# A change to a kernel

A Trainium2 kernel in Tile for eight cores. Each change is traced through the code before it is run; then its result is given, and at the end why.

## The inputs

From the reference program:

~~~python
kernel_name = 'mk_prb_d1_jaxref_r8_91c94c'
~~~

The reference program's inputs, by name, type and shape, before any split over the cores:

~~~text
L0_attn_x: bfloat16 [8, 512, 128]
L0_attn_Wq: bfloat16 [128, 512]
L0_attn_Wk: bfloat16 [128, 512]
L0_attn_Wv: bfloat16 [128, 512]
L0_attn_Wa: bfloat16 [128, 512]
L0_attn_ba: bfloat16 [512]
L0_attn_Wo: bfloat16 [512, 128]
L0_attn_gamma: bfloat16 [128]
L0_attn_beta: bfloat16 [128]
L0_ffn_Wqkv: bfloat16 [6, 128, 3072]
L0_ffn_q_scale: bfloat16 [6, 64]
L0_ffn_k_scale: bfloat16 [6, 64]
L0_ffn_Wo: bfloat16 [6, 1024, 128]
L0_ffn_ln_g: bfloat16 [6, 128]
L0_ffn_ln_b: bfloat16 [6, 128]
L0_ffn_W1: bfloat16 [6, 128, 682]
L0_ffn_b1: bfloat16 [6, 682]
L0_ffn_W2: bfloat16 [6, 341, 128]
L0_ffn_b2: bfloat16 [6, 128]
~~~

## The kernel

This version passes the check below.

~~~python
import numpy as np
import ml_dtypes
from concourse import mybir
import concourse.bass as bass
F32 = mybir.dt.float32
BF = mybir.dt.bfloat16
ALU = mybir.AluOpType
ACT = mybir.ActivationFunctionType
AX = mybir.AxisListType
NEG = -1e30
NL = 6
ACTB = 2
FOFF = 400
C = 256
bf = ml_dtypes.bfloat16
def input_shard_spec():
    return {"L0_attn_x": (("core_a", "core_b", "hbm"), None, None)}
def _consts():
    P = np.arange(128)
    cols = {}
    parts = []
    n = 0
    def put(name, arr):
        nonlocal n
        a = np.zeros((128, arr.shape[1]), np.float32)
        a[: arr.shape[0]] = arr
        cols[name] = (n, arr.shape[1])
        parts.append(a)
        n += arr.shape[1]
    put("ident", np.eye(128))
    put("cen", np.eye(128) - 1.0 / 128)
    put("mean", np.full((128, 128), 1.0 / 128))
    nq = np.zeros((128, 4, 128))
    for p in P:
        for g in range(4):
            nq[p, g, 4 * g + p // 32] = 1
    put("nq", nq.reshape(128, 512))
    sel = np.zeros((16, 4, 128))
    for g in range(4):
        for a in range(4):
            sel[4 * g + a, g, 32 * a : 32 * a + 32] = 1
    put("sel", sel.reshape(16, 512))
    i4 = np.zeros((33, 128))
    for w in range(4):
        i4[:32, 32 * w : 32 * w + 32] = np.eye(32)
    i4[32, :32] = 1
    put("i4", i4)
    i = np.arange(32)[:, None]
    j = np.arange(64)[None, :]
    band = np.where((i <= j) & (j <= i + 32), 0.0, NEG)
    m1 = np.zeros((33, 2, 64))
    m1[:32, 0] = band
    m1[:32, 1] = band
    m1[32, 0, :32] = NEG
    put("m1", m1.reshape(33, 128))
    put("m1z", m1[:32].reshape(32, 128))
    half = np.arange(0, 64, 2).astype(np.float64)
    inv = 1.0 / 10000.0 ** (half / 64)
    t = np.arange(512)
    ang = t[None, :] * inv[:, None]
    sc = ((half + 25.6) / 89.6)[:, None] ** ((t - 256) / 16.0)[None, :]
    cs, sn = np.cos(ang), np.sin(ang)
    base = np.stack([cs * sc, sn * sc, cs / sc, sn / sc], 1)
    put("base", np.tile(base, (4, 1, 1)).reshape(128, 2048))
    tt = np.arange(128)
    M = np.zeros((128, 9, 128))
    T0, T1 = tt[:, None], tt[None, :]
    for li, h in enumerate([1, 2, 4, 8, 16, 32, 64]):
        same = (T0 // h) == (T1 // h)
        odd = ((T1 // h) % 2) == 1
        M[:, li] = same & np.where(odd, T0 <= T1, T0 > T1)
    M[:, 7] = T0 <= T1
    M[:, 8] = T0 > T1
    put("M", M.reshape(128, 1152))
    mk = np.zeros((128, 6, 32))
    s = np.arange(32)[:, None]
    u = np.arange(32)[None, :]
    for li, h in enumerate([0, 1, 2, 4, 8, 16]):
        m = (s == u) if h == 0 else (((s // h) % 2 == 0) & (u // h == s // h + 1))
        mk[:, li] = np.tile(m, (4, 1))
    put("mk", mk.reshape(128, 192))
    nk = np.zeros((128, 128))
    nk[:64, :64] = 1
    nk[64:, 64:] = 1
    put("nk", nk)
    o1 = np.zeros((128, 256))
    o1[0] = 1
    put("ones", o1)
    return np.concatenate(parts, 1).astype(bf), cols
def kernel(tc, ins, outs):
    nc = tc.nc
    V, S, G, T = nc.vector, nc.scalar, nc.gpsimd, nc.tensor
    out = outs[0]
    carr, cc = _consts()
    cdram = nc.inline_tensor(carr, name="kconsts")
    idf = nc.inline_tensor(np.eye(128, dtype=np.float32), name="kident")
    x_in = ins["L0_attn_x"]
    pools = [
        tc.sbuf_pool(name="cst", bufs=1),
        tc.sbuf_pool(name="wt", bufs=1),
        tc.sbuf_pool(name="wk", bufs=2),
        tc.sbuf_pool(name="gl", bufs=1),
        tc.psum_pool(name="ps", bufs=1),
    ]
    cst, wt, wk, gl, pp = [p.__enter__() for p in pools]
    ptag = ["p"]
    def sm(name, dt=F32):
        if name == "s1":
            return pp.tile([128, 512], F32, name=name, tag="s", bufs=2)
        return pp.tile([128, 512 if dt == F32 else 1024], dt, name=name, tag=ptag[0], bufs=(4 if ptag[0] == "p" else 2))
    mm = T.matmul
    ncol = carr.shape[1]
    c0, c1, c2 = cc["nq"][0], cc["base"][0], cc["M"][0]
    Wq, Wo_, W1_, W2_, B1_ = (ins["L0_ffn_" + k] for k in ("Wqkv", "Wo", "W1", "W2", "b1"))
    xtok = cst.tile([128, 4, 128], BF, name="xtok")
    call = cst.tile([128, ncol], BF, name="call")
    qks = cst.tile([12, 64], BF, name="qks")
    vecs = cst.tile([56, 128], BF, name="vecs")
    G.memset(vecs[:], 0.0)
    wqkv, wqk, wo, w1, w2 = [], [], [], [], []
    def load_qk(l):
        a = wt.tile([128, 2048], BF, name="wst", tag="wst", bufs=1)
        nc.sync.dma_start(out=a[:], in_=Wq[l][:, 0:2048])
        return a
    def load_layer(l, a, first=False):
        qk = wt.tile([128, 8, 2, 4, 32], BF, name="wqk", tag="wqk", bufs=2)
        for s_ in range(2):
            src = a[:, 1024 * s_ : 1024 * s_ + 1024].rearrange("c (g a x d) -> c x g a d", g=4, a=4, x=2)
            for x in range(2):
                dst = qk[:, 4 * s_ : 4 * s_ + 4, x]
                if not first:
                    G.tensor_copy(dst, src[:, x])
                elif x == 0:
                    V.tensor_copy(dst, src[:, x])
                else:
                    G.tensor_copy(dst, src[:, x])
        av = wt.tile([128, 1024], BF, name="wvv", tag="wvv", bufs=2)
        nc.sync.dma_start(out=av[:], in_=Wq[l][:, 2048:3072])
        o = wt.tile([128, 8, 128], BF, name="wo", tag="wo", bufs=2)
        nc.sync.dma_start(out=o[:], in_=Wo_[l].rearrange("(k p) c -> p k c", p=128))
        u = wt.tile([128, 2, 384], BF, name="w1", tag="w1", bufs=2)
        G.memset(u[:, :, 341:384], 0.0)
        nc.sync.dma_start(out=u[:, :, 0:341], in_=W1_[l].rearrange("c (x n) -> c x n", x=2))
        d = wt.tile([128, 3, 128], BF, name="w2", tag="w2", bufs=2)
        G.memset(d[64:128, 2, :], 0.0)
        nc.sync.dma_start(out=d[:, 0:2, :], in_=W2_[l][0:256].rearrange("(k p) c -> p k c", p=128))
        nc.sync.dma_start(out=d[0:85, 2, :], in_=W2_[l][256:341])
        wqk.append(qk)
        wqkv.append(av)
        wo.append(o)
        w1.append(u)
        w2.append(d)
    nc.sync.dma_start(out=xtok[:], in_=x_in[0].rearrange("(a p) c -> p a c", p=128))
    nc.scalar.dma_start(out=call[:, 0:c0], in_=cdram[:, 0:c0])
    a0 = load_qk(0)
    nc.scalar.dma_start(out=qks[0:6, :], in_=ins["L0_ffn_q_scale"][:, :])
    nc.scalar.dma_start(out=qks[6:12, :], in_=ins["L0_ffn_k_scale"][:, :])
    nc.scalar.dma_start(out=call[:, c1:c2], in_=cdram[:, c1:c2])
    nc.sync.dma_start(out=call[:, c0:c1], in_=cdram[:, c0:c1])
    def load_vecs():
        nc.sync.dma_start(out=vecs[0:6, :], in_=ins["L0_ffn_ln_g"][:, :])
        nc.sync.dma_start(out=vecs[6:12, :], in_=ins["L0_ffn_ln_b"][:, :])
        nc.sync.dma_start(out=vecs[12:18, :], in_=ins["L0_ffn_b2"][:, :])
        nc.sync.dma_start(out=vecs[18:19, :], in_=ins["L0_attn_gamma"][:].unsqueeze(0))
        nc.sync.dma_start(out=vecs[19:20, :], in_=ins["L0_attn_beta"][:].unsqueeze(0))
        for x in range(2):
            r0 = 20 + 18 * x
            nc.sync.dma_start(out=vecs[r0 : r0 + 12, :], in_=B1_[:, 341 * x : 341 * x + 256].rearrange("l (m p) -> l m p", p=128))
            nc.sync.dma_start(out=vecs[r0 + 12 : r0 + 18, 0:85], in_=B1_[:, 341 * x + 256 : 341 * x + 341])
    gW = {}
    ba = cst.tile([128, 512], BF, name="ba")
    gWo = wt.tile([128, 4, 128], BF, name="gWo")
    identf = cst.tile([128, 128], F32, name="identf")
    for k in ("Wq", "Wk", "Wv", "Wa"):
        gW[k] = wt.tile([128, 512], BF, name="g" + k)
    def late_loads():
        for k in ("Wq", "Wk", "Wv", "Wa"):
            nc.sync.dma_start(out=gW[k][:], in_=ins["L0_attn_" + k][:, :])
        nc.sync.dma_start(out=gWo[:], in_=ins["L0_attn_Wo"][:].rearrange("(k p) c -> p k c", p=128))
        G.memset(ba[:], 0.0)
        nc.sync.dma_start(out=ba[0:1, :], in_=ins["L0_attn_ba"][:].unsqueeze(0))
        nc.sync.dma_start(out=call[:, c2:ncol], in_=cdram[:, c2:ncol])
        nc.sync.dma_start(out=identf[:], in_=idf[:, :])
    def K(name, rows=128):
        o, w = cc[name]
        return call[0:rows, o : o + w]
    ident, cenM, meanM = K("ident"), K("cen"), K("mean")
    nq = K("nq").rearrange("p (g m) -> p g m", g=4)
    sel = K("sel").rearrange("p (g m) -> p g m", g=4)
    i4 = K("i4")
    m1 = K("m1").rearrange("p (t j) -> p t j", t=2)
    m1z = K("m1z").rearrange("p (t j) -> p t j", t=2)
    base = K("base").rearrange("p (s t) -> p s t", s=4)
    Mx = K("M").rearrange("p (l t) -> p l t", l=9)
    mk = K("mk").rearrange("p (l t) -> p l t", l=6)
    nk = K("nk")
    ones = K("ones")
    eps = cst.tile([128, 1], F32, name="eps")
    G.memset(eps[:], 1e-5)
    one1 = cst.tile([128, 1], F32, name="one1")
    G.memset(one1[:], 1.0)
    vws = []
    for c in range(2):
        vw = cst.tile([128, 8, 512], BF, name=f"vw{c}")
        if c == 0:
            G.memset(vw[0:32, 0, :], 0.0)
            G.memset(vw[64:96, 0, :], 0.0)
        vws.append(vw)
    S.preload_act_table_set("natural_log_exp_and_others")
    last = [None]
    nosync = mybir.DependencyInfo(mybir.DependencyClass.NoSync, mybir.DependencyReason.DATA)
    def act(*a, **k):
        ins_ = S.activation(*a, **k)
        if last[0] is not None:
            tc.add_manual_dep(ins_.ins, last[0].ins.name, nosync, reason="act set")
        since.append(ins_)
        return ins_
    since = []
    def act_gelu(parts):
        before = list(since)
        with tc.high_priority(offset=5000):
            gs = [act(o, i_, ACT.Gelu, bias=b_) for o, i_, b_ in parts]
        with tc.high_priority(offset=5000):
            p_ = S.preload_act_table_set("natural_log_exp_and_others")
        for g_ in gs:
            tc.add_manual_dep(p_.ins, g_.ins.name, nosync, reason="act set")
        last[0] = p_
        since.clear()
    def ln_core(src, n, o32, nm):
        cen = sm("cen_" + nm)
        mm(cen[:, 0:n], cenM, src, start=True, stop=True)
        sq = wk.tile([128, n], BF, name="lnsq", tag=f"lnsq{n}", bufs=(1 if n > 256 else 2))
        S.activation(sq[:], cen[:, 0:n], ACT.Square)
        va = cen[:, 256 : 256 + n]
        mm(va, meanM, sq[:], start=True, stop=True)
        lv = wk.tile([128, n], F32, name="lnlv", tag=f"lnlv{n}", bufs=(1 if n > 256 else 2))
        act(lv[:], va, ACT.Ln, bias=eps[:])
        rs = wk.tile([128, n], F32, name="lnrs", tag=f"lnrs{n}", bufs=(1 if n > 256 else 2))
        act(rs[:], lv[:], ACT.Exp, scale=-0.5)
        V.tensor_mul(o32, cen[:, 0:n], rs[:])
    xp = sm("xp", BF)
    for a in range(4):
        T.transpose(xp[:, 128 * a : 128 * a + 128], xtok[:, a, :], ident)
    xT = cst.tile([128, 512], BF, name="xT")
    V.tensor_copy(xT[:], xp[:, 0:512])
    load_layer(0, a0, True)
    load_vecs()
    xn = cst.tile([128, 512], F32, name="xn")
    for c in range(2):
        ln_core(xT[:, C * c : C * c + C], C, xn[:, C * c : C * c + C], "x0")
    pq = sm("pq")
    qkr = cst.tile([12, 2, 4, 32], BF, name="qkr")
    V.tensor_copy(qkr[:], qks[:].rearrange("l (x d) -> l x d", x=2).unsqueeze(2).to_broadcast([12, 2, 4, 32]))
    for x in range(2):
        mm(pq[:, 12 * x : 12 * x + 12], qkr[:, x].rearrange("l a d -> l (a d)"), ident[0:12, 0:12], start=True, stop=True)
    qkv_s = cst.tile([128, 2, 12], F32, name="qkv_s")
    V.tensor_copy(qkv_s[:], pq[:, 0:24].rearrange("p (x l) -> p x l", x=2))
    nqs = cst.tile([128, 2, 12], F32, name="nqs")
    V.tensor_scalar(nqs[:], qkv_s[:], -1.0, None, op0=ALU.mult)
    def tables(l):
        tabs = []
        for s in range(2):
            tb = wk.tile([128, 2, 2, 512], BF, name=f"tab{s}", tag=f"tab{s}", bufs=1)
            ci = 6 * s + l
            for x in range(2):
                V.tensor_scalar(tb[:, 0, x, :], base[:, 2 * s, :], qkv_s[:, x, ci : ci + 1], None, op0=ALU.mult)
                src = (qkv_s if x == 0 else nqs)[:, x, ci : ci + 1]
                V.tensor_scalar(tb[:, 1, x, :], base[:, 2 * s + 1, :], src, None, op0=ALU.mult)
            tabs.append(tb)
        return tabs
    def first_xs(c):
        xs = wk.tile([128, 290], BF, name="xs", tag=f"xs{c}")
        src = xn[:, C * c : C * c + C]
        V.tensor_copy(xs[0:64, 32 : 32 + C], src[0:64])
        V.tensor_copy(xs[64:128, 33 : 33 + C], src[64:128])
        return xs
    def halo_xs(c, xs, prev):
        if c == 0:
            G.memset(xs[:, 0:33], 0.0) if False else None
            G.memset(xs[:, 0:32], 0.0)
            G.memset(xs[64:128, 32:33], 0.0)
        else:
            G.tensor_copy(xs[:, 0:32], prev[:, 256:288])
            G.tensor_copy(xs[64:128, 32:33], prev[64:128, 288:289])
    def attn(l, c, xs, xres, res):
        cur = xs[:, 32 : 32 + C]
        tsl = slice(C * c, C * c + C)
        Rq = wk.tile([128, 4, 2, C], BF, name="Rq", tag=f"Rq{c}", bufs=1)
        Rk = wk.tile([128, 4, 2, 32 + C], BF, name="Rk", tag=f"Rk{c}", bufs=1)
        hist["Rk", l, c] = Rk
        if c == 0:
            G.memset(Rk[:, :, :, 0:32], 0.0)
        else:
            G.tensor_copy(Rk[:, :, :, 0:32], hist["Rk", l, 0][:, :, :, C : C + 32])
        def proj(s, gg, raw):
            for g2 in range(2):
                g = 2 * gg + g2
                pb = sm("qkp")
                wv = wqk[l][:, 4 * s + g].rearrange("c x a d -> c x (a d)")
                for x in range(2):
                    mm(pb[:, C * x : C * x + C], wv[:, x], cur, start=True, stop=True)
                S.activation(raw[:, g].rearrange("p x t -> p (x t)"), pb[:], ACT.Copy)
        def rot(s, gg, raw, dst, eng):
            gsl = slice(2 * gg, 2 * gg + 2)
            tb = tabd[l][s]
            t1 = wk.tile([128, 2, 2, C], BF, name="t1", tag="t1", bufs=3)
            V.tensor_mul(t1[:], raw[:, gsl], tb[:, 0, :, tsl].unsqueeze(1).to_broadcast([128, 2, 2, C]))
            uu = wk.tile([128, 2, 2, C], BF, name="uu", tag="uu", bufs=3)
            eng.tensor_mul(uu[:], raw[:, gsl], tb[:, 1, :, tsl].unsqueeze(1).to_broadcast([128, 2, 2, C]))
            V.tensor_add(dst[:, gsl, 0], t1[:, :, 0], uu[:, :, 1])
            V.tensor_add(dst[:, gsl, 1], t1[:, :, 1], uu[:, :, 0])
        def norm(s, np_):
            nn = wk.tile([128, C], F32, name="nn", tag=f"nn{c}", bufs=1)
            V.tensor_scalar(nn[:], np_[:, 0:C], 1e-24, None, op0=ALU.max)
            act(nn[:], nn[:], ACT.Ln)
            rr = wk.tile([128, C], BF, name="rr", tag=f"rr{s}{c}", bufs=1)
            act(rr[:], nn[:], ACT.Exp, scale=-0.5)
            return rr
        def bcmul(rr, gg, dst):
            gsl = slice(2 * gg, 2 * gg + 2)
            bc = wk.tile([128, 2, C], BF, name="bc", tag="bc", bufs=2)
            bp = sm("bcp")
            for g2 in range(2):
                mm(bp[:, C * g2 : C * g2 + C], sel[:, 2 * gg + g2, :], rr[:], start=True, stop=True)
            S.activation(bc[:].rearrange("p g t -> p (g t)"), bp[:], ACT.Copy)
            V.tensor_mul(dst[:, gsl], dst[:, gsl], bc[:].unsqueeze(2).to_broadcast([128, 2, 2, C]))
        def squares(s, gg, raw, np_, eng):
            sq = wk.tile([128, 2, 2, C], BF, name=f"sq{s}", tag=f"sq{s}", bufs=2)
            eng.tensor_mul(sq[:], raw[:, 2 * gg : 2 * gg + 2], raw[:, 2 * gg : 2 * gg + 2])
            for g2 in range(2):
                g = 2 * gg + g2
                for x in range(2):
                    mm(np_[:, 0:C], nq[:, g, :], sq[:, g2, x, :], start=(g == 0 and x == 0), stop=(g == 3 and x == 1))
        Kd = Rk[:, :, :, 32:]
        rq = wk.tile([128, 4, 2, C], BF, name="raw0", tag=f"raw0{c}", bufs=1)
        rk = wk.tile([128, 4, 2, C], BF, name="raw1", tag=f"raw1{c}", bufs=1)
        for gg in range(2):
            proj(0, gg, rq)
        npq = sm("npq")
        yield 1.6
        for gg in range(2):
            proj(1, gg, rk)
            squares(0, gg, rq, npq, G)
        yield 2.0
        if c == 0:
            tabd[l] = tables(l)
        npk = sm("npk")
        for gg in range(2):
            squares(1, gg, rk, npk, V)
            rot(0, gg, rq, Rq[:], V)
            yield 2.0
        rrk = norm(1, npk)
        for gg in range(2):
            rot(1, gg, rk, Kd, V)
            yield 2.0
        rrq = norm(0, npq)
        vt_ = wk.tile([128, 2, 1024], BF, name="vtok", tag=f"vtok{c}", bufs=1)
        hist["vt", l, c] = vt_
        Wv = wqkv[l].rearrange("c (k par d) -> c par k d", par=2, d=64)
        for tt in range(2):
            for par in range(2):
                vp = sm("vp")
                mm(vp[:], xs[:, 32 + 128 * tt : 160 + 128 * tt], Wv[:, par], start=True, stop=True)
                S.activation(vt_[:, tt, 512 * par : 512 * par + 512], vp[:], ACT.Copy)
        vw = vws[c]
        for par in range(2):
            ds_ = slice(512 * par, 512 * par + 512)
            for wm in range(4):
                src = vt_[32 * wm : 32 * wm + 32, :, ds_]
                p0 = 64 * par + 32
                nc.sync.dma_start(out=vw[p0 : p0 + 32, wm : wm + 5 : 4, :], in_=src)
                p0 = 64 * par
                if wm < 3:
                    nc.sync.dma_start(out=vw[p0 : p0 + 32, wm + 1 : wm + 6 : 4, :], in_=src)
                else:
                    nc.sync.dma_start(out=vw[p0 : p0 + 32, 4, :], in_=src[:, 0])
                    if c == 1:
                        nc.sync.dma_start(out=vw[p0 : p0 + 32, 0, :], in_=hist["vt", l, 0][96:128, 1, ds_])
        for gg in range(2):
            bcmul(rrk, gg, Kd)
            bcmul(rrq, gg, Rq[:])
            yield 2.5
        ngm = wk.tile([128, 4, 2, 4], F32, name="ngm", tag=f"ngm{c}", bufs=1)
        Pn = wk.tile([128, 2, 2, 64, 8], BF, name="Pn", tag=f"raw1{c}", bufs=1)
        m1c = (m1 if c == 0 else m1z)
        for a in range(4):
            sp = sm("s1")
            spv = sp[:].rearrange("p (t g j) -> p t g j", t=2, g=4)
            mm(spv, i4, m1c.unsqueeze(2).to_broadcast([128, 2, 4, 64]), start=True, stop=False)
            rs_ = slice(32 * a, 32 * a + 32)
            for tt in range(2):
                for g in range(4):
                    for x in range(2):
                        for w in range(4):
                            q0 = 128 * tt + 32 * w
                            o = 256 * tt + 64 * g
                            mm(sp[32 * w : 32 * w + 32, o : o + 64], Rq[rs_, g, x, q0 : q0 + 32], Rk[rs_, g, x, q0 : q0 + 64], start=False, stop=(x == 1 and tt == 1 and g == 3),
                               tile_position=(32 * a, 32 * w))
            V.tensor_reduce(ngm[:, a], spv, axis=AX.X, op=ALU.max, negate=(a < ACTB))
            if a < ACTB:
                V.tensor_scalar(ngm[:, a], ngm[:, a], 8.0, None, op0=ALU.mult)
                for tt in range(2):
                    for g in range(4):
                        act(Pn[:, tt, a % 2, :, a // 2 + 2 * g], spv[:, tt, g], ACT.Exp, scale=8.0, bias=ngm[:, a, tt, g : g + 1])
            else:
                td = wk.tile([128, 2, 4, 64], F32, name="td", tag="td", bufs=2)
                V.tensor_tensor(td[:], spv, ngm[:, a].unsqueeze(3).to_broadcast([128, 2, 4, 64]), op=ALU.subtract)
                act(Pn[:, :, a % 2, :, a // 2 : 8 : 2].rearrange("p t j g -> p t g j"), td[:], ACT.Exp, scale=8.0)
            yield 2.0
        pt = wk.tile([128, 8, C], BF, name="pt", tag=f"pt{c}", bufs=1)
        for tt in range(2):
            hs = wk.tile([128, 2, 32, 8], BF, name="hs", tag=f"hs{c}", bufs=1)
            V.tensor_add(hs[:], Pn[:, tt, :, 0:32], Pn[:, tt, :, 32:64])
            den = wk.tile([128, 16], F32, name="den", tag=f"den{c}", bufs=2)
            V.tensor_reduce(den[:].rearrange("p (r k) -> p r k", r=2), hs[:].rearrange("p r j k -> p r k j"), axis=AX.X, op=ALU.add)
            V.reciprocal(den[:], den[:])
            rd = wk.tile([128, 16], BF, name="rd", tag=f"rd{c}", bufs=2)
            V.tensor_copy(rd[:], den[:])
            V.tensor_mul(Pn[:, tt], Pn[:, tt], rd[:].rearrange("p (r k) -> p r k", r=2).unsqueeze(2).to_broadcast([128, 2, 64, 8]))
            tp = sm("tp", BF)
            for k in range(8):
                T.transpose(tp[:, 128 * k : 128 * k + 128], Pn[:, tt, :, :, k].rearrange("p r j -> p (r j)"), ident)
            S.activation(pt[:, :, 128 * tt : 128 * tt + 128], tp[:].rearrange("p (k q) -> p k q", k=8), ACT.Copy)
            yield 2.0
        ot = wk.tile([128, 8, C], BF, name="ot", tag=f"raw0{c}", bufs=1)
        for kk in range(4):
            op = sm("op")
            for k2 in range(2):
                k = 2 * kk + k2
                for w in range(8):
                    for par in range(2):
                        rs_ = slice(64 * par, 64 * par + 64)
                        o = C * k2 + 32 * w
                        mm(op[rs_, o : o + 32], vw[rs_, w, 64 * k : 64 * k + 64], pt[rs_, k, 32 * w : 32 * w + 32], start=True, stop=True, tile_position=(64 * par, 64 * par))
            S.activation(ot[:, 2 * kk : 2 * kk + 2].rearrange("p k t -> p (k t)"), op[:], ACT.Copy)
            yield 0.7
        prio[c] = FOFF
        yield 0.1
        yp = sm("yp")
        for b in range(8):
            mm(yp[:, 0:C], wo[l][:, b, :], ot[:, b, :], start=(b == 0), stop=(b == 7))
        x2 = wk.tile([128, 258], BF, name="x2s", tag=f"x2s{c}")
        V.tensor_add(x2[0:64, 0:C], yp[0:64, 0:C], xres[0:64])
        V.tensor_add(x2[64:128, 1 : C + 1], yp[64:128, 0:C], xres[64:128])
        x1 = wk.tile([128, C], F32, name="x1", tag=f"x1{c}", bufs=1)
        V.tensor_add(x1[:], yp[:, 0:C], xres)
        res["x2", c], res["x1", c] = x2, x1
        yield 2.5
    colv = cst.tile([128, 56], F32, name="colv")
    def late_vecs():
        late_loads()
        pv = sm("pv")
        mm(pv[:, 0:56], vecs[:], ident[0:56, 0:56], start=True, stop=True)
        V.tensor_copy(colv[:], pv[:, 0:56])
    def ffn(l, c, x2, x2prev, x1, res):
        if c == 0:
            G.memset(x2[64:128, 0:1], 0.0)
        else:
            G.tensor_copy(x2[64:128, 0:1], x2prev[64:128, C : C + 1])
        xh = wk.tile([128, C], BF, name="xh", tag=f"xh{c}", bufs=1)
        ln_core(x2[:, 0:C], C, xh[:], "f")
        yield 2.0
        xf = wk.tile([128, C], BF, name="xf", tag=f"xf{c}", bufs=1)
        V.tensor_scalar(xf[:], xh[:], colv[:, l : l + 1], colv[:, 6 + l : 7 + l], op0=ALU.mult, op1=ALU.add)
        hb = [sm("hp") for _ in range(3)]
        slot = {(1, 0): (0, 0), (1, 1): (0, C), (1, 2): (1, 0), (0, 0): (1, C), (0, 1): (2, 0), (0, 2): (2, C)}
        hp = {}
        for y in (1, 0):
            for m in range(3):
                i_, o = slot[y, m]
                hp[y, m] = hb[i_][:, o : o + C]
                mm(hp[y, m], w1[l][:, y, 128 * m : 128 * m + 128], xf[:], start=True, stop=True)
        def b1c(y, m):
            i_ = 20 + 18 * y + (2 * l + m if m < 2 else 12 + l)
            return colv[:, i_ : i_ + 1]
        yield 3.0
        ge = wk.tile([128, 3, C], BF, name="ge", tag=f"ge{c}", bufs=1)
        act_gelu([(ge[:, m], hp[1, m], b1c(1, m)) for m in range(3)])
        ac = wk.tile([128, 3, C], BF, name="ac", tag=f"ac{c}", bufs=1)
        for m in range(3):
            V.scalar_tensor_tensor(ac[:, m], hp[0, m], b1c(0, m), ge[:, m], op0=ALU.add, op1=ALU.mult)
        yp = sm("y2p")
        for m in range(3):
            mm(yp[:, 0:C], w2[l][:, m, :], ac[:, m, :], start=(m == 0), stop=(m == 2))
        b2 = colv[:, 12 + l : 13 + l]
        xs = None
        if l < NL - 1:
            xs = wk.tile([128, 290], BF, name="xs", tag=f"xs{c}")
            V.scalar_tensor_tensor(xs[0:64, 32 : 32 + C], yp[0:64, 0:C], b2[0:64], x1[0:64], op0=ALU.add, op1=ALU.add)
            V.scalar_tensor_tensor(xs[64:128, 33 : 33 + C], yp[64:128, 0:C], b2[64:128], x1[64:128], op0=ALU.add, op1=ALU.add)
        xo = wk.tile([128, C], F32, name="xo", tag=f"xo{c}", bufs=2)
        V.scalar_tensor_tensor(xo[:], yp[:, 0:C], b2, x1[:], op0=ALU.add, op1=ALU.add)
        res["xs", c], res["xo", c] = xs, xo
        prio[c] = 0
        yield 2.0
    basef = cst.tile([128, 512], F32, name="basef")
    def gla():
        xg1 = gl.tile([128, 512], BF, name="xg1")
        V.tensor_copy(xg1[:], xn[:])
        xg2 = gl.tile([128, 512], BF, name="xg2")
        for c in range(2):
            ln_core(xg1[:, C * c : C * c + C], C, xg2[:, C * c : C * c + C], "g")
        xg = gl.tile([128, 512], BF, name="xg")
        V.tensor_scalar(xg[:], xg2[:], colv[:, 18:19], colv[:, 19:20], op0=ALU.mult, op1=ALU.add)
        G.tensor_add(basef[:], xn[:], xT[:])
        for P in range(4):
            yield from gla_pair(P, xg)
    def flat(t_):
        return t_.rearrange("p a t -> p (a t)")
    def gla_pair(P, xg):
        ps = slice(128 * P, 128 * P + 128)
        qT = gl.tile([128, 512], BF, name="qT")
        kr = gl.tile([128, 512], BF, name="kr")
        for nm, dst in (("Wq", qT), ("Wk", kr)):
            b = sm("gqk")
            mm(b[:], gW[nm][:, ps], xg[:], start=True, stop=True)
            S.activation(dst[:], b[:], ACT.Copy)
        yield 1
        ksq = gl.tile([128, 512], BF, name="ksq")
        G.tensor_mul(ksq[:], kr[:], kr[:])
        n2 = sm("gn2")
        mm(n2[:], nk[:], ksq[:], start=True, stop=True)
        n3 = gl.tile([128, 512], F32, name="n3")
        V.tensor_scalar(n3[:], n2[:], 1e-24, None, op0=ALU.max)
        act(n3[:], n3[:], ACT.Ln)
        act(n3[:], n3[:], ACT.Exp, scale=-0.5)
        kT = gl.tile([128, 512], BF, name="kT")
        G.tensor_mul(kT[:], n3[:], kr[:])
        yield 1
        vt = gl.tile([128, 4, 128], BF, name="vt")
        la = gl.tile([128, 512], F32, name="la")
        b = sm("gv")
        for c in range(4):
            mm(b[:, 128 * c : 128 * c + 128], xg[:, 128 * c : 128 * c + 128], gW["Wv"][:, ps], start=True, stop=True)
        S.activation(vt[:].rearrange("p c t -> p (c t)"), b[:], ACT.Copy)
        z = sm("gz")
        for c in range(4):
            mm(z[:, 128 * c : 128 * c + 128], xg[:, 128 * c : 128 * c + 128], gW["Wa"][:, ps], start=True, stop=False)
            mm(z[:, 128 * c : 128 * c + 128], ones[:, 0:128], ba[:, ps], start=False, stop=True)
        az = gl.tile([128, 512], F32, name="az")
        act(az[:], z[:], ACT.Abs)
        act(az[:], az[:], ACT.Exp, scale=-1.0)
        act(az[:], az[:], ACT.Ln, bias=one1[:])
        V.scalar_tensor_tensor(la[:], z[:], 0.0, az[:], op0=ALU.min, op1=ALU.subtract)
        yield 1
        lhi = gl.tile([128, 512], BF, name="lhi")
        G.tensor_copy(lhi[:], la[:])
        llo = gl.tile([128, 512], BF, name="llo")
        G.tensor_sub(llo[:], la[:], lhi[:])
        af = gl.tile([128, 4, 2, 128], BF, name="af")
        G.memset(af[:].rearrange("p c r t -> p (c r t)"), 0.0)
        def expo(li, dst):
            b = sm("gG")
            for c in range(4):
                cs = slice(128 * c, 128 * c + 128)
                mm(b[:, cs], lhi[:, cs], Mx[:, li, :], start=True, stop=False)
                mm(b[:, cs], llo[:, cs], Mx[:, li, :], start=False, stop=True)
            act(dst[:], b[:], ACT.Exp)
            return b
        acc = gl.tile([128, 2, 4, 32], BF, name="acc")
        def gram(a_, b_, off, sz, step):
            gg_ = [sm("gram"), sm("gram")]
            for c in range(4):
                for b in range(128 // step):
                    for par in range(2):
                        rs_ = slice(64 * par, 64 * par + 64)
                        t0 = 128 * c + step * b
                        pb = step * b if step < 128 else 0
                        mm(gg_[par][pb : pb + sz, sz * c : sz * c + sz], a_[rs_, t0 : t0 + sz], b_[rs_, t0 + off : t0 + off + sz], start=True, stop=True, tile_position=(64 * par, pb))
            return gg_
        def maskmul(dst, gg_, mi):
            for par in range(2):
                V.tensor_mul(dst[:, par], gg_[par][:, 0:128].rearrange("p (n t) -> p n t", t=32), mk[:, mi, :].unsqueeze(1).to_broadcast([128, 4, 32]))
        maskmul(acc[:], gram(kT, qT, 0, 32, 32), 0)
        for li, h in enumerate([1, 2, 4, 8, 16, 32, 64]):
            E_ = gl.tile([128, 512], BF, name="E_", bufs=2)
            expo(li, E_)
            QK = gl.tile([128, 512], BF, name="QK", bufs=2)
            for half_, src in ((0, kT), (1, qT)):
                vsl = lambda t_: t_[:].rearrange("p (n r h) -> p n r h", r=2, h=h)[:, :, half_, :]
                V.tensor_mul(vsl(QK), vsl(E_), vsl(src))
            yield 1
            if h <= 16:
                tmp = gl.tile([128, 2, 4, 32], BF, name="gtmp", bufs=2)
                maskmul(tmp[:], gram(QK, QK, 0, 32, 32), li + 1)
                G.tensor_add(acc[:], acc[:], tmp[:])
            else:
                gg_ = gram(QK, QK, h, h, 2 * h)
                for u in range(64 // h):
                    r0 = 2 * h * u
                    for par in range(2):
                        S.activation(af[r0 : r0 + h, :, par, r0 + h : r0 + 2 * h], gg_[par][r0 : r0 + h, 0 : 4 * h].rearrange("p (n t) -> p n t", t=h), ACT.Copy)
        yield 1
        for b in range(4):
            rs_ = slice(32 * b, 32 * b + 32)
            G.tensor_copy(af[rs_, :, :, 32 * b : 32 * b + 32].rearrange("p c r t -> p r c t"), acc[rs_])
        at = gl.tile([128, 4], F32, name="at")
        E2 = gl.tile([128, 512], BF, name="E_", bufs=2)
        b = expo(7, E2)
        act(at[:], b[:].rearrange("p (c t) -> p c t", c=4)[:, :, 127], ACT.Exp)
        Qp = gl.tile([128, 512], BF, name="Qp", tag="ksq")
        V.tensor_mul(Qp[:], qT[:], E2[:])
        E3 = gl.tile([128, 512], BF, name="E_", bufs=2)
        expo(8, E3)
        Ks = gl.tile([128, 512], BF, name="Ks", tag="kr")
        V.tensor_mul(Ks[:], kT[:], E3[:])
        yield 1
        kst = gl.tile([128, 3, 128], BF, name="kst")
        kb = sm("kstp", BF)
        for c in range(3):
            T.transpose(kb[:, 128 * c : 128 * c + 128], Ks[:, 128 * c : 128 * c + 128], ident)
        S.activation(kst[:].rearrange("p c t -> p (c t)"), kb[:, 0:384], ACT.Copy)
        Sp = None
        Sb = [None]
        kv = sm("kv")
        for c in range(3):
            for par in range(2):
                mm(kv[64 * par : 64 * par + 64, 64 * c : 64 * c + 64], kst[:, c, 64 * par : 64 * par + 64], vt[:, c, 64 * par : 64 * par + 64], start=True, stop=True)
        for c in range(3):
            kvv = kv[:, 64 * c : 64 * c + 64]
            Sn = gl.tile([128, 64], F32, name="Sn", bufs=2)
            if c == 0:
                V.tensor_copy(Sn[:], kvv)
            else:
                V.scalar_tensor_tensor(Sn[:], Sp[:], at[:, c : c + 1], kvv, op0=ALU.mult, op1=ALU.add)
            sb_ = gl.tile([128, 64], BF, name=f"Sb{c}")
            G.tensor_copy(sb_[:], Sn[:])
            Sb.append(sb_)
            Sp = Sn
        yield 1
        oT = gl.tile([128, 512], BF, name="oT")
        o_ = sm("go")
        for c in range(4):
            for par in range(2):
                rs_ = slice(64 * par, 64 * par + 64)
                mm(o_[rs_, 128 * c : 128 * c + 128], vt[:, c, 64 * par : 64 * par + 64], af[:, c, par, :], start=True, stop=(c == 0))
                if c:
                    mm(o_[rs_, 128 * c : 128 * c + 128], Sb[c][rs_, :], Qp[rs_, 128 * c : 128 * c + 128], start=False, stop=True)
        S.activation(oT[:], o_[:], ACT.Copy)
        y = sm("gy")
        mm(y[:], gWo[:, P, :], oT[:], start=True, stop=True)
        V.tensor_add(basef[:], basef[:], y[:])
    xss = [first_xs(0), first_xs(1)]
    tabd = {}
    def stream(c):
        xs, xr = xss[c], xn[:, C * c : C * c + C]
        for l in range(NL):
            if c == 0:
                if l < NL - 1:
                    load_layer(l + 1, load_qk(l + 1))
            halo_xs(c, xs, hist["xs", l] if c else None)
            hist["xs", l] = xs if c == 0 else hist["xs", l]
            yield 0.5
            yield from attn(l, c, xs, xr, res)
            if c == 0:
                hist["x2", l] = res["x2", 0]
            yield from ffn(l, c, res["x2", c], hist["x2", l], res["x1", c], res)
            xs, xr = res["xs", c], res["xo", c][:]
    res, hist = {}, {}
    prio = {}
    ended = []
    def finish(c):
        ptag[0] = "p"
        V.tensor_add(basef[:, C * c : C * c + C], basef[:, C * c : C * c + C], res["xo", c][:])
        mine = cst.tile([128, 256], BF, name=f"mine{c}")
        fo = sm("fo")
        for a in range(2):
            T.transpose(fo[:, 128 * a : 128 * a + 128], basef[:, C * c + a : C * c + C : 2], identf[:])
        S.activation(mine[:], fo[:, 0:256], ACT.Copy)
        every = wt.tile([128, 8, 256], BF, name=f"every{c}", tag="wst", bufs=1) if c == 0 else wt.tile([128, 8, 256], BF, name=f"every{c}", tag="wqk", bufs=2)
        with tc.collective(replica_groups=[list(range(8))], shared_outs=[every[:]], sems=1) as cl:
            (recv,) = cl.sems
            cl.remote_dma_broadcast_einops(every[:], mine[:], remote_sem=recv, repeat="R p f -> S p R f")
            cl.wait_inc(recv, 16, acquire=[every[:]])
        for h, eng in ((0, nc.sync), (1, nc.scalar)):
            eng.dma_start(out=out[4 * h : 4 * h + 4, C * c : C * c + C, :].rearrange("r (p a) c -> p r (a c)", a=2), in_=every[:, 4 * h : 4 * h + 4, :])
    streams = [[0.0, 0, stream(0), 1.0], [24.0, 1, stream(1), 1.0], [30.0, 2, gla(), 4.5]]
    lv = [False]
    while streams:
        cur = min(streams)
        if cur[0] > 8.0 and not lv[0]:
            late_vecs()
            lv[0] = True
        try:
            pr = prio.get(cur[1], 0)
            ptag[0] = "g" if cur[1] == 2 else "p"
            if pr:
                with tc.high_priority(offset=pr):
                    cur[0] += next(cur[2]) * cur[3]
            else:
                cur[0] += next(cur[2]) * cur[3]
        except StopIteration:
            streams.remove(cur)
            if cur[1] < 2:
                ended.append(cur[1])
            if not any(u[1] == 2 for u in streams):
                for c in ended:
                    finish(c)
                ended.clear()
    ptag[0] = "p"
    for p in reversed(pools):
        p.__exit__(None, None, None)
~~~

## The check

Each version is built for the chip and then run in the instruction-level simulator with its race detector on. The run must end, and the outputs must be finite and agree with the reference within bounds. A version can fail by a data race, a semaphore race, a deadlock, NaN or inf, wrong values, a read of memory that it has not written, or a refusal by the build. The simulator fills memory that was never written with NaN and refuses most reads of bytes that still belong to an earlier tile. Tile gives a tile its slot at its first write; tiles of one tag take their slots in the order in which the code first writes them, while other ready work may be reordered; a deadlock over slots is found when the kernel is built.

## Change 1, to the kernel above

~~~diff
--- before.py
+++ after.py
@@ -107,7 +107,7 @@
     def sm(name, dt=F32):
         if name == "s1":
             return pp.tile([128, 512], F32, name=name, tag="s", bufs=2)
-        return pp.tile([128, 512 if dt == F32 else 1024], dt, name=name, tag=ptag[0], bufs=(4 if ptag[0] == "p" else 2))
+        return pp.tile([128, 512 if dt == F32 else 1024], dt, name=name, tag=ptag[0], bufs=(4 if ptag[0] == "p" else 1))
     mm = T.matmul
     ncol = carr.shape[1]
     c0, c1, c2 = cc["nq"][0], cc["base"][0], cc["M"][0]
@@ -336,11 +336,13 @@
         rk = wk.tile([128, 4, 2, C], BF, name="raw1", tag=f"raw1{c}", bufs=1)
         for gg in range(2):
             proj(0, gg, rq)
+        fresh[c] = rq[:, 3, 0, :]
         npq = sm("npq")
         yield 1.6
         for gg in range(2):
             proj(1, gg, rk)
             squares(0, gg, rq, npq, G)
+        fresh[c] = rk[:, 3, 0, :]
         yield 2.0
         if c == 0:
             tabd[l] = tables(l)
@@ -348,10 +350,12 @@
         for gg in range(2):
             squares(1, gg, rk, npk, V)
             rot(0, gg, rq, Rq[:], V)
+            fresh[c] = Rq[:, 2 * gg + 1, 1, :]
             yield 2.0
         rrk = norm(1, npk)
         for gg in range(2):
             rot(1, gg, rk, Kd, V)
+            fresh[c] = Kd[:, 2 * gg + 1, 1, :]
             yield 2.0
         rrq = norm(0, npq)
         vt_ = wk.tile([128, 2, 1024], BF, name="vtok", tag=f"vtok{c}", bufs=1)
@@ -379,6 +383,7 @@
         for gg in range(2):
             bcmul(rrk, gg, Kd)
             bcmul(rrq, gg, Rq[:])
+            fresh[c] = Rq[:, 2 * gg + 1, 1, :]
             yield 2.5
         ngm = wk.tile([128, 4, 2, 4], F32, name="ngm", tag=f"ngm{c}", bufs=1)
         Pn = wk.tile([128, 2, 2, 64, 8], BF, name="Pn", tag=f"raw1{c}", bufs=1)
@@ -406,6 +411,7 @@
                 td = wk.tile([128, 2, 4, 64], F32, name="td", tag="td", bufs=2)
                 V.tensor_tensor(td[:], spv, ngm[:, a].unsqueeze(3).to_broadcast([128, 2, 4, 64]), op=ALU.subtract)
                 act(Pn[:, :, a % 2, :, a // 2 : 8 : 2].rearrange("p t j g -> p t g j"), td[:], ACT.Exp, scale=8.0)
+            fresh[c] = Pn[:, 0, a % 2].rearrange("p j k -> p (j k)")[:, 0:256]
             yield 2.0
         pt = wk.tile([128, 8, C], BF, name="pt", tag=f"pt{c}", bufs=1)
         for tt in range(2):
@@ -421,6 +427,7 @@
             for k in range(8):
                 T.transpose(tp[:, 128 * k : 128 * k + 128], Pn[:, tt, :, :, k].rearrange("p r j -> p (r j)"), ident)
             S.activation(pt[:, :, 128 * tt : 128 * tt + 128], tp[:].rearrange("p (k q) -> p k q", k=8), ACT.Copy)
+            fresh[c] = pt[:, 0:2, 128 * tt : 128 * tt + 128]
             yield 2.0
         ot = wk.tile([128, 8, C], BF, name="ot", tag=f"raw0{c}", bufs=1)
         for kk in range(4):
@@ -433,6 +440,7 @@
                         o = C * k2 + 32 * w
                         mm(op[rs_, o : o + 32], vw[rs_, w, 64 * k : 64 * k + 64], pt[rs_, k, 32 * w : 32 * w + 32], start=True, stop=True, tile_position=(64 * par, 64 * par))
             S.activation(ot[:, 2 * kk : 2 * kk + 2].rearrange("p k t -> p (k t)"), op[:], ACT.Copy)
+            fresh[c] = ot[:, 2 * kk, :]
             yield 0.7
         prio[c] = FOFF
         yield 0.1
@@ -461,6 +469,7 @@
         ln_core(x2[:, 0:C], C, xh[:], "f")
         yield 2.0
         xf = wk.tile([128, C], BF, name="xf", tag=f"xf{c}", bufs=1)
+        fresh[c] = xh[:]
         V.tensor_scalar(xf[:], xh[:], colv[:, l : l + 1], colv[:, 6 + l : 7 + l], op0=ALU.mult, op1=ALU.add)
         hb = [sm("hp") for _ in range(3)]
         slot = {(1, 0): (0, 0), (1, 1): (0, C), (1, 2): (1, 0), (0, 0): (1, C), (0, 1): (2, 0), (0, 2): (2, C)}
@@ -490,6 +499,7 @@
             V.scalar_tensor_tensor(xs[64:128, 33 : 33 + C], yp[64:128, 0:C], b2[64:128], x1[64:128], op0=ALU.add, op1=ALU.add)
         xo = wk.tile([128, C], F32, name="xo", tag=f"xo{c}", bufs=2)
         V.scalar_tensor_tensor(xo[:], yp[:, 0:C], b2, x1[:], op0=ALU.add, op1=ALU.add)
+        fresh[c] = ac[:, 2, :]
         res["xs", c], res["xo", c] = xs, xo
         prio[c] = 0
         yield 2.0
@@ -558,20 +568,21 @@
             act(dst[:], b[:], ACT.Exp)
             return b
         acc = gl.tile([128, 2, 4, 32], BF, name="acc")
-        def gram(a_, b_, off, sz, step):
-            gg_ = [sm("gram"), sm("gram")]
-            for c in range(4):
-                for b in range(128 // step):
-                    for par in range(2):
+        def gram(a_, b_, off, sz, step, use):
+            for par in range(2):
+                gt = sm("gram")
+                for c in range(4):
+                    for b in range(128 // step):
                         rs_ = slice(64 * par, 64 * par + 64)
                         t0 = 128 * c + step * b
                         pb = step * b if step < 128 else 0
-                        mm(gg_[par][pb : pb + sz, sz * c : sz * c + sz], a_[rs_, t0 : t0 + sz], b_[rs_, t0 + off : t0 + off + sz], start=True, stop=True, tile_position=(64 * par, pb))
-            return gg_
-        def maskmul(dst, gg_, mi):
-            for par in range(2):
-                V.tensor_mul(dst[:, par], gg_[par][:, 0:128].rearrange("p (n t) -> p n t", t=32), mk[:, mi, :].unsqueeze(1).to_broadcast([128, 4, 32]))
-        maskmul(acc[:], gram(kT, qT, 0, 32, 32), 0)
+                        mm(gt[pb : pb + sz, sz * c : sz * c + sz], a_[rs_, t0 : t0 + sz], b_[rs_, t0 + off : t0 + off + sz], start=True, stop=True, tile_position=(64 * par, pb))
+                use(par, gt)
+        def maskmul(dst, mi):
+            def use(par, gt):
+                V.tensor_mul(dst[:, par], gt[:, 0:128].rearrange("p (n t) -> p n t", t=32), mk[:, mi, :].unsqueeze(1).to_broadcast([128, 4, 32]))
+            return use
+        gram(kT, qT, 0, 32, 32, maskmul(acc[:], 0))
         for li, h in enumerate([1, 2, 4, 8, 16, 32, 64]):
             E_ = gl.tile([128, 512], BF, name="E_", bufs=2)
             expo(li, E_)
@@ -582,14 +593,14 @@
             yield 1
             if h <= 16:
                 tmp = gl.tile([128, 2, 4, 32], BF, name="gtmp", bufs=2)
-                maskmul(tmp[:], gram(QK, QK, 0, 32, 32), li + 1)
+                gram(QK, QK, 0, 32, 32, maskmul(tmp[:], li + 1))
                 G.tensor_add(acc[:], acc[:], tmp[:])
             else:
-                gg_ = gram(QK, QK, h, h, 2 * h)
-                for u in range(64 // h):
-                    r0 = 2 * h * u
-                    for par in range(2):
-                        S.activation(af[r0 : r0 + h, :, par, r0 + h : r0 + 2 * h], gg_[par][r0 : r0 + h, 0 : 4 * h].rearrange("p (n t) -> p n t", t=h), ACT.Copy)
+                def put_af(par, gt):
+                    for u in range(64 // h):
+                        r0 = 2 * h * u
+                        S.activation(af[r0 : r0 + h, :, par, r0 + h : r0 + 2 * h], gt[r0 : r0 + h, 0 : 4 * h].rearrange("p (n t) -> p n t", t=h), ACT.Copy)
+                gram(QK, QK, h, h, 2 * h, put_af)
         yield 1
         for b in range(4):
             rs_ = slice(32 * b, 32 * b + 32)
@@ -657,6 +668,13 @@
             yield from ffn(l, c, res["x2", c], hist["x2", l], res["x1", c], res)
             xs, xr = res["xs", c], res["xo", c][:]
     res, hist = {}, {}
+    warm = pp.tile([128, 512], F32, name="warm", tag="warm", bufs=1)
+    fresh = {}
+    def keep_warm(c, n):
+        if fresh.get(c) is not None and n:
+            with tc.high_priority(offset=-300):
+                for _ in range(n):
+                    mm(warm[:, 0:256], ident, fresh[c], start=True, stop=True)
     prio = {}
     ended = []
     def finish(c):
@@ -689,6 +707,8 @@
                     cur[0] += next(cur[2]) * cur[3]
             else:
                 cur[0] += next(cur[2]) * cur[3]
+            if cur[1] < 2:
+                keep_warm(cur[1], 4)
         except StopIteration:
             streams.remove(cur)
             if cur[1] < 2:
~~~

### Trace

1. The diff, hunk by hunk:
   - `sm`: tag "g" goes from 2 buffers to 1 in PSUM.
   - `attn`: `fresh[c]` is set to slices of `rq`, `rk`, `Rq`, `Kd`, `Rq`, `Pn`, `pt` and `ot`, each before a yield.
   - `ffn`: `fresh[c]` is set to `xh[:]`, later to `ac[:, 2, :]`.
   - `gram`/`maskmul`/`put_af`: one PSUM tile at a time, consumed through the callback `use(par, gt)`.
   - After `stream`: new PSUM tile `warm`, dict `fresh`, function `keep_warm`, which issues 4 matmuls into `warm[:, 0:256]`.
   - Driver loop: `keep_warm(cur[1], 4)` after each successful `next` of streams 0 and 1.

2. PSUM space. Before: "p" 4, "g" 2, "s" 2, which is 8 banks. After: 4 + 1 + 2 + 1 ("warm") = 8 banks of 2 KiB per partition. The Trainium skill's PSUM page gives 8 banks, so this is exactly full and fits.

3. Does any code with tag "g" need two live tiles now that there is one slot? In `gla_pair`, each `gqk` bank is copied out before the next. `gv` is read by `S.activation(vt[:]...)` before `z` is first written. `expo(7, E2)` returns `b`, read by `act(at[:], ...)` before `expo(8, E3)` writes its tile. `kb` is read into `kst` before `kv` is written. `kv` is read in the `Sn` loop before `o_`, and `o_` before `y`. `ln_core` holds one tile, `cen`. `late_vecs` may run with the previous `ptag`, yet takes one tile, `pv`, read at once, and no "g" tile is live over a yield of `gla`. One slot is enough.

4. `gram` by hand. For `sz=32, step=32`: par 0 writes `gt[pb:pb+32, 32c:32c+32]` with pb = 0, 32, 64, 96 and c = 0..3, covering 128 partitions by 128 columns, which is what `maskmul` reads. For h=32, step 64: pb = 0, 64, columns 0..127; `put_af` reads r0 = 0, 64, `0:128`. For h=64: pb = 0, columns 0..255; it reads rows 0..63, `0:256`. All reads are covered. Both row tiles now use one bank in turn, but the second tile's first write waits until the first tile's reader has finished, and that reader waited for the first tile's matmuls. `put_af` is called at once, so its closure over `h` has the right value.

5. `warm`: every matmul has `start=True`, K=128 and 128 output partitions, writes 256 fp32 columns (1024 bytes, one bank) and has no reader. Successive writes are on TensorE, whose matmuls complete in program order. Operand `ident` is BF and all `fresh` slices are BF. The 3-D slice `pt[:, 0:2, 128*tt:...]` has 2 x 128 = 256 elements; a 3-D moving operand against a 2-D output already occurs with `Wv[:, par]` into `vp[:]`. Sizes match.

6. Slot order: is any `fresh` read traced after its slot passes to a later tile? `rk` (tag `raw1{c}`, 1 buffer) is read at the second yield of `attn`; `fresh` then moves to `Rq` before `Pn` takes that slot. `ot` stays in `fresh` through the yields 0.1, 2.5 and the first `ffn` yield; the next `rq` on tag `raw0{c}` comes in the next layer, after `fresh` has become `xh` and then `ac`. `ac` is read at the next layer's `yield 0.5`, before the next `ac`. All these reads precede the handover, so no slot cycle arises.

7. Are the bytes of each `fresh` slice written before the read? `rq[:, 3, 0, :]` and `rk[:, 3, 0, :]` come from `proj` with gg=1, g=3. `Rq[:, 2*gg+1, 1, :]` and the `Kd` slice come from `rot`'s second add. `pt[:, 0:2, ...]` comes from the copy over all 8 k. `ot[:, 2*kk, :]`, `xh[:]` and `ac[:, 2, :]` are written whole. These close.

8. The `Pn` slice remains. `Pn` is `[128, 2, 2, 64, 8]`; `fresh[c] = Pn[:, 0, a % 2].rearrange("p j k -> p (j k)")[:, 0:256]` takes j = 0..31 with every k = 0..7.
   - Trip a=0 (`a < ACTB`, ACTB=2): the write is `Pn[:, tt, a % 2, :, a // 2 + 2 * g]`, so r=0 and k = 0, 2, 4, 6 for g = 0..3.
   - Nothing has written k = 1, 3, 5, 7 of r=0. Of the 256 elements read, 128 are unwritten in this tile.
   - Trip a=1: the same with r=1, again only even k.
   - Trip a=2: `Pn[:, :, 0, :, 1:8:2]` fills odd k of r=0; its slice is then whole. Trip a=3 fills r=1.

9. Could scheduling hide this, since `high_priority(offset=-300)` delays the warm matmuls? The a=2 write to odd k of r=0 follows the warm read in the trace and overlaps its bytes, so Tile orders it behind that read. The read at a=0 is therefore never after the fill. `keep_warm` runs after the `yield 2.0` inside the a loop, with `fresh[0]` not None, so the four matmuls are issued in stream 0, layer 0.

10. What do those bytes hold? `Pn` uses tag `raw1{c}` with 1 buffer, the slot of `rk`. `rk` is 4*2*256 = 2048 BF elements, 4096 bytes per partition; `Pn` is 2*2*64*8 = 2048 elements, also 4096 bytes. The odd-k bytes still belong to `rk`. The simulator refuses such a read. That the product in `warm` is never used does not help, because the operand read itself is refused.

11. Weighing. The single "g" slot, the `gram` split and the eight banks hold. The one fault is the `Pn` read after trips a=0 and a=1, certain on every schedule and met in the first layer of stream 0. No deadlock or race precedes it. The forecast is a refused read of bytes that still hold the earlier tile `rk`.

Verdict before the run: it reads memory that it has not written, or goes out of bounds (chance of passing: 4 in 100).

### Result

The version read memory that it had not written, or went out of bounds.

~~~text
concourse.bass_interp.WorkerFailure: Worker process crashed during simulation: 1 (exit code 1), 2 (exit code 1), 3 (exit code 1), 4 (exit code 1), 5 (exit code 1), 6 (exit code 1), 7 (exit code 1), 8 (exit code 1)
Worker 1 raised RuntimeError: Attempt to read data for sbuf tensor Pn_434 (id: 76) accessed memory that's potentially conflicting with
- raw1_233 (line 336, id: 51)
(The other workers' errors are in this exception's `raised`, and on stderr.)
~~~

## Trying a fix

Steps 8 and 10 found it: Pn_434 is the a=0 operand, whose odd k are unwritten, and raw1_233 from line 336 is `rk`, the slot's earlier owner. The repair must name only elements that trip a filled; no other `fresh` slice has this slip.

~~~diff
--- before.py
+++ after.py
@@ -412,5 +412,5 @@
                 V.tensor_tensor(td[:], spv, ngm[:, a].unsqueeze(3).to_broadcast([128, 2, 4, 64]), op=ALU.subtract)
                 act(Pn[:, :, a % 2, :, a // 2 : 8 : 2].rearrange("p t j g -> p t g j"), td[:], ACT.Exp, scale=8.0)
-            fresh[c] = Pn[:, 0, a % 2].rearrange("p j k -> p (j k)")[:, 0:256]
+            fresh[c] = Pn[:, 0, a % 2, :, a // 2 : 8 : 2]
             yield 2.0
         pt = wk.tile([128, 8, C], BF, name="pt", tag=f"pt{c}", bufs=1)
~~~

The slice `a // 2 : 8 : 2` names four k, exactly those that trip a writes for tt=0 over all 64 j, in both branches. That gives 64 x 4 = 256 elements, matching `warm[:, 0:256]`. Slots and banks stay as they are. The new operand is three-dimensional with a step of 2; a three-dimensional operand and a stepped read of `Pn` both occur already. The remaining risk is a fault later in the run that the crash hid. Chance of passing: 90 in 100.

The patched version passed the check.

The pass confirms that the refused read is gone and that the other hunks together hold in the simulator; none was tested alone, and the version was not run on a chip. The patch cures the fault and adds no order. All four `keep_warm` calls of the loop still read `Pn`; given up is the contiguous operand, now stepped by 2. That a repair must name only elements that trip a filled was too strict: elements filled by earlier trips serve as well. Setting the old slice only when `a >= ACTB` would therefore also mend it by the code (not run): `fresh[c]` would stay on `Rq` for the first two trips, and the slice is whole from a=2 on.

## Why change 1 failed

The rule is the check's own: most reads of bytes that still belong to an earlier tile are refused, and the matmul's operand read here is one of them. Before the change the first reader of `Pn` was `V.tensor_add(hs[:], ...)`, traced after all four trips of a had filled every k.

On a chip the stale values would enter only `warm`, which nothing reads, and each product starts afresh, so by the code the outputs would be unharmed (not run).

The trace in hindsight. Step 8 decided it, by expanding the written k indices against the slice, and step 10's slot sharing holds.

Step 9's placement in stream 0, layer 0 follows from the yields: yield values summing to 17.1 in the driver loop precede trip a=0, below the 24.0 at which stream 1 starts; the message does not name the stream.

The patched version's pass agrees with the doubts closed in steps 2 to 7: eight PSUM banks, the single "g" slot, the split `gram` and the other `fresh` slices all stayed in it. Only the refused slice was changed.

To carry over. When a change adds a reader of a tile that a loop fills in interleaved strides, list which indices have been written by the point of the read, earlier trips included, and compare them with the slice read there, especially where the tile reuses another tile's slot. An unused result does not excuse the operand read from this check.
